# A change to a kernel

A Trainium2 kernel in raw Bass for eight cores. Each change is traced through the code before it is run; then its result is given, and at the end why.

## The inputs

The reference program's inputs, by name, type and shape, before any split over the cores:

~~~text
L0_attn_x: float32 [4, 1024, 128]
L0_attn_ln_w: float32 [128]
L0_attn_ln_b: float32 [128]
L0_attn_W_in: float32 [128, 512]
L0_attn_conv_w: float32 [256, 1, 4]
L0_attn_conv_b: float32 [256]
L0_attn_W_xproj: float32 [256, 136]
L0_attn_W_dt: float32 [8, 256]
L0_attn_b_dt: float32 [256]
L0_attn_A_log: float32 [256, 64]
L0_attn_D: float32 [256]
L0_attn_W_out: float32 [256, 128]
L0_ffn_wqkv: float32 [2, 128, 1536]
L0_ffn_q_scale: float32 [2, 64]
L0_ffn_k_scale: float32 [2, 64]
L0_ffn_wo: float32 [2, 512, 128]
L0_ffn_ln_g: float32 [2, 128]
L0_ffn_ln_b: float32 [2, 128]
L0_ffn_w1: float32 [2, 128, 682]
L0_ffn_b1: float32 [2, 682]
L0_ffn_w2: float32 [2, 341, 128]
L0_ffn_b2: float32 [2, 128]
L0_c: float32 [4, 128]
L0_wmod: float32 [128, 768]
~~~

## The kernel

This version passes the check below. Parts that the changes do not touch are left out, as marked.

~~~python
from contextlib import ExitStack
import numpy as np
import concourse.bass as bass
from concourse import mybir
F32 = mybir.dt.float32
BF16 = mybir.dt.bfloat16
ALU = mybir.AluOpType
ACT = mybir.ActivationFunctionType
AX = mybir.AxisListType.X
P = 128
BATCHES = 4
CORES = 8
PARTS = CORES // BATCHES
L = 1024
BANK = 512
NC2 = L // BANK
D = 128
HALVES = 2
DI = HALVES * P
NS = 64
TAPS = 4
RANK = D // 16
GRP = 32
NG = 2 * NS // GRP
LAYERS = 2
HEADS = 8
DH = 64
WIN = 64
PAIRS = HEADS // 2
INNER = HEADS * DH
HID = int(D * 4 * 2 / 3)
FB = 3
FROWS = [min(P, HID - P * f) for f in range(FB)]
OWN = 9 * WIN
REACH = LAYERS * (WIN + 2)
HALO = 4
LIVE = OWN + HALO
WARM = L - LIVE
OFF = L - OWN
LW = LIVE // NC2
KEPT = L - OWN
assert OWN - REACH + HALO >= KEPT and LIVE % NC2 == 0
AW = OWN + WIN
CW = AW // NC2
A0 = L - AW
NWIN = OWN // WIN
CWIN = CW // WIN
ATILES = AW // P
BLOCKS = 2 * PAIRS
SQUARES = 2 * PAIRS
STEPS = NC2 * BLOCKS
CCOLS = [(WIN - HALO, CW), (CW, AW)]
FCOLS = [(WIN, CW), (CW, AW)]
TILES = BANK // P
T_BLOCKS = 4
T_PAIRS = T_BLOCKS // 2
TURNED = T_BLOCKS * P
UPRIGHT = LIVE - TURNED
T0 = L - TURNED
ROWS_B = 4
C_PIECES = 8
C_PIECE = NS // C_PIECES
EARLY = (BANK - HALVES * UPRIGHT) // HALVES
STATES = 3
WARM_UPS = 12
TURNS = 4
DA_BANK = 4
HT_BANK = 3
SPANS = [(0, slice(0, BANK)), (0, slice(BANK, L)), (1, slice(0, L))]
UP_BANK = 2
EPS = 1e-5
GELU = "gelu_and_others"
EXP = "exp_and_others"
LOG = "natural_log"
SILU = "silu_and_others"
LOG_EXP = "natural_log_exp_and_others"
LN2 = float(np.log(2.0))
NORM_SHIFT = 20
LN_SLACK = 2e-7
class Steps:
    def __init__(self, eng, sem):
        self.eng, self.sem, self.k = eng, sem, 0
    def done(self, inst):
        inst.then_inc(self.sem, 1)
        self.k += 1
        return self.k
    def wait(self, k=None):
        self.eng.wait_ge(self.sem, self.k if k is None else k)
FFN_IN_ATTN = {7: [("wo", 0, 0)], 8: [("dev", 0, 0)], 9: [("var", 0, 0)], 11: [("norm", 0, 0)]}
FFN_BETWEEN = [[("ag", 0, 0), ("wo", 1, 0), ("ag", 0, 1), ("ag", 0, 2), ("dev", 1, 0), ("w2", 0, 0), ("var", 1, 0)],
               [("ag", 0, 0), ("wo", 1, 0), ("ag", 0, 1), ("dev", 1, 0), ("ag", 0, 2), ("var", 1, 0), ("w2", 0, 0)]]
FFN_IN_PROJ = {0: [("norm", 1, 0)], 1: [("ag", 1, 0)], 3: [("ag", 1, 1)], 4: [("ag", 1, 2)], 6: [("w2", 1, 0)]}
VALUES_AT = {8: (0, 1), 9: (2,), 10: (3,), 11: (4,)}
ACT_NORM_AT = 8
DVE_NORM_AT = {9: (0, 1), 10: (2, 3)}
QUERY_NORMS_AT = 12
INV_AT = {12: (0, 1), 13: (2, 3)}
SCALED_AT = {13: (0, 1), 14: (2, 3)}
LATE_INV_AT = {1: range(0, 4)}
PREPARE_AT = range(11, 17)
WO_BANKS = (5, 4)
W2_BANKS = (3, 5)
def row_banks(ch, f, last):
    return (0, 1) if f == 1 and (ch == 0 or last) else (6, 7)
VECS = {"ln_w": 1, "ln_b": 1, "c": 1, "flag": 1, "conv_b": HALVES, "b_dt": HALVES, "D": HALVES, "qk": 4 * LAYERS,
        "ln_g": LAYERS, "ln_b2": LAYERS, "b2": LAYERS, "b1": 2 * FB * LAYERS}
def adaln_block(nc, x, vecs, W_in, conv_w, W_xproj, W_dt, A_log, W_out, wqkv, wo, w1, w2, wmod,
                k_ident, k_centre, k_heads, k_spread, k_mask, k_tables, out):
    b_rows = nc.dram_tensor("b_rows", (NS, L), F32, kind="Internal").ap()
    c_rows = nc.dram_tensor("c_rows", (NS, UPRIGHT), F32, kind="Internal").ap()
    with ExitStack() as ctx:
        def sb(name, shape, dt=F32):
            return ctx.enter_context(nc.sbuf_tensor(name, shape, dt))
        def sem(name):
            return ctx.enter_context(nc.semaphore(name))
        ps = ctx.enter_context(nc.psum_tensor("ps", [P, 8, BANK], F32))
        def banks(first, n=NC2, rows=slice(0, P)):
            return ps[rows, first:first + n, :].rearrange("p a b -> p (a b)")
        ident = sb("ident", [P, P])
        ident16 = sb("ident16", [P, P], BF16)
        centre = sb("centre", [P, P])
        mean_col = sb("mean_col", [P, 1])
# ... lines 123 to 144 left out
        unhead = sb("unhead", [P, P])
        mask = sb("mask", [P, 2, BANK], BF16)
        ARENA = 35700
        arena = sb("arena", [P, ARENA])
        used = [0]
        def carve(n):
            a = arena[:, used[0]:used[0] + n]
            used[0] += n
            assert used[0] <= ARENA, used[0]
            return a
        def carve3(a, n):
            return carve(a * n).rearrange("p (a n) -> p a n", a=a)
# ... lines 157 to 165 left out
        A = carve3(HALVES, NS)
# ... lines 167 to 191 left out
        LN_WIDTHS = (BANK, BANK, CW)
        N_SCALED = 6
        def decay(m):
            return banks(DA_BANK + NC2 * m)
        def blocks_of(width):
            return [min(c, width - P) for c in range(0, width, P)]
        def pair_of(k):
            return slice(2 * k, 2 * k + 2)
        def layer_weights(take):
            return {"qkv": take(3 * INNER), "rot": take(2 * INNER), "o": take(PAIRS * D), "1": take(2 * HID),
                    "2": take(FB * D), "tables": take(4 * AW)}
# ... lines 203 to 205 left out
        def take_first(n):
            taken[0] += n
            return first_weights[:, taken[0] - n:taken[0]]
# ... lines 209 to 232 left out
        fdev, fsq = lnB[:, 0:CW], lnB[:, BANK:BANK + CW]
        names = """consts_in centre_in x0_in x1_in vecs_in warm_up mod_in mamba_in attn_in silu_c mod_ps mod_sb consts_ok prep_ok a_ok
            ln_dev ln_sq ln_var_ps ln_eps ln_rstd ln_bc ln_kept hres_ok gate_ok xn_ok xi_ps conv_ok xc_ps z_ps u_ok zs_ok
            wxt_ps wxt_ok wstep_ps wstep_ok bc_ps bc_ok b_out c_out dt_ps sp_abs sp_y sp_t sp_relu sp_ok du_ok up_free up_acc
            ct_ps ct_ok dbu_ok dbp_ok tail_ok da_ok h_ok hc_ok y_acc ht_ps ht_ok yt_acc y_up gated gated_t back_ps gated_up
            mix_ps x1_ok batch_ok
            ident16_ok qbd_ok w0_in w1_in w0_ok w1_ok hs_ok v_ps v_ok v_moved qk_ps sq_ok ss_ps halves_ok raw_ok
            norm_log norm_exp norm_min inv_ps qcol_ps q_ok k_ok
            sim_ps max_ok exp_ok sum_ok rsum_ok prob_ok pt_ps pt_ok o_ps o_ok wo_ps attn_ok fs_ok
# ... lines 242 to 256 left out
        def layer_loads(l):
            full = (FB - 1) * P
            return [(w_qkv[l], wqkv[l]), (tables[l], k_tables),
                    (w_o[l], wo[l].rearrange("(a p) n -> p a n", p=P)), (w_1[l], w1[l]),
                    (w_2[l][:, 0:FB - 1, :], w2[l, 0:full].rearrange("(a p) n -> p a n", p=P)),
                    (w_2[l][0:FROWS[-1], FB - 1, :], w2[l, full:HID])]
        N_LOADS = len(layer_loads(0))
        weights_in, weights_ok = [s["w0_in"], s["w1_in"]], [s["w0_ok"], s["w1_ok"]]
        def head_halves(w):
            return w[:, 0:2 * INNER].rearrange("p (h a d) -> p h a d", a=2, d=DH // 2)
        def table(act, name):
            act.sem_inc(s["marks"], 1)
            act.preload_act_table_set(name)
# ... lines 270 to 278 left out
            for dst, src in layer_loads(0):
                sp.dma_start(dst, src).then_inc(weights_in[0], 16)
            sp.dma_start(heads[:], k_heads).then_inc(s["consts_in"], 16)
            def b_load(G):
                sp.dma_start(B_row[G % ROWS_B], b_rows[G:G + 1].broadcast_to([P, L])).then_inc(b_in[G % ROWS_B], 16)
            sp.wait_ge(s["bc_ok"], NC2)
            sp.dma_start(b_rows, bc[0:NS]).then_inc(s["b_out"], 16)
            sp.dma_start(c_rows, bc[NS:2 * NS, WARM:T0]).then_inc(s["c_out"], 16)
            sp.wait_ge(s["b_out"], 16)
            def c_load(k):
                states = slice(k * C_PIECE, (k + 1) * C_PIECE)
                sp.dma_start(C_up[:, states, :], c_rows[states].unsqueeze(0).broadcast_to([P, C_PIECE, UPRIGHT]))\
                    .then_inc(c_in[k], 16)
            for G in range(2):
                b_load(G)
            sp.wait_ge(s["c_out"], 16)
            c_load(0)
            for G in range(2, ROWS_B):
                b_load(G)
            for G in range(ROWS_B, NS):
                sp.wait_ge(s["dbu_ok"], G - ROWS_B + 1)
                sp.wait_ge(s["dbp_ok"], HALVES * (G - ROWS_B + 1))
                b_load(G)
                if G % C_PIECE == ROWS_B and G // C_PIECE + 1 < C_PIECES:
                    c_load(G // C_PIECE + 1)
            sp.wait_ge(s["batch_ok"], NC2)
            for dst, src in layer_loads(1):
                sp.dma_start(dst, src).then_inc(weights_in[1], 16)
            for l in range(LAYERS):
                sp.wait_ge(s["v_ok"], ATILES * (l + 1) + 2)
                sp.dma_start(vtok[0:WIN, 1:NWIN:2, :], vtok[WIN:P, 0:NWIN - 1:2, :]).then_inc(s["v_moved"], 16)
                sp.dma_start(vtok[WIN:P, 1:NWIN:2, :], vtok[0:WIN, 2:NWIN:2, :]).then_inc(s["v_moved"], 16)
            for ch, (c0, c1) in enumerate(FCOLS):
                sp.wait_ge(s["end_ok"], ch + 1)
                sp.dma_start(out[:, c0 - WIN:c1 - WIN], xT[:, A0 + c0:A0 + c1]).then_inc(s["stored"], 16)
            sp.wait_ge(s["stored"], 16 * NC2)
        @block.tensor
        def _(pe):
            def variances(bank, squares, t0, width):
                for t, c in enumerate(blocks_of(width)):
                    mm = pe.matmul(ps[:, bank, t:t + 1], squares[:, t0 + c:t0 + c + P], mean_col[:], start=True, stop=True)
                return mm
            def on_all_rows(bank, ch, width):
                for t in range(len(blocks_of(width))):
                    n = min(P, width - t * P)
                    mm = pe.matmul(ps[:, bank, t * P:t * P + n], rstd[:, ch, t:t + 1].broadcast_to([P, P]),
                                   ident[:, P - n:], start=True, stop=True)
                return mm
            def deviations(src, waits):
                for ch in range(NC2):
                    pe.wait_ge(*waits[ch])
                    x_ch = src(ch)
                    pe.matmul(ps[:, 4 + ch, 0:x_ch.shape[1]], centre[:], x_ch, start=True, stop=True)\
                        .then_inc(s["ln_dev"], 1)
            def ln_variances(q):
                for ch in range(NC2):
                    pe.wait_ge(s["ln_sq"], NC2 * q + ch + 1)
                    variances(6 + ch, lnB, ch * BANK, LN_WIDTHS[q]).then_inc(s["ln_var_ps"], 1)
            def ln_roots(q):
                for ch in range(NC2):
                    pe.wait_ge(s["ln_rstd"], NC2 * q + ch + 1)
                    on_all_rows(6 + ch, ch, LN_WIDTHS[q]).then_inc(s["ln_bc"], 1)
            def chunk(ap, ch, width=BANK, first=0):
                return ap[:, first + ch * width:first + (ch + 1) * width]
            for name in ("pt_ps", "o_ps"):
                pe.sem_inc(s[name], 2)
            pe.wait_ge(s["warm_up"], 1)
            for k in range(WARM_UPS):
                pe.matmul(ps[:, 7, :], warm_tile[:, 0:P], warm_tile, start=True, stop=True)
            pe.wait_ge(s["centre_in"], 16)
            deviations(lambda ch: chunk(xT, ch), [(x_in[ch], 16) for ch in range(NC2)])
            ln_variances(0)
            pe.wait_ge(s["silu_c"], 1)
            pe.wait_ge(s["mod_in"], 16 * len(mod_loads))
            for j in range(6):
                mm = pe.matmul(ps[:, 0, j:j + 1], wmod_s[:, j * D:(j + 1) * D], silu_c[:], start=True, stop=True)
            mm.then_inc(s["mod_ps"], 1)
            ln_roots(0)
            deviations(lambda ch: chunk(hres, ch), [(s["hres_ok"], ch + 1) for ch in range(NC2)])
            ln_variances(1)
            ln_roots(1)
            pe.wait_ge(s["mamba_in"], 16 * len(mamba_loads))
            for m in range(HALVES):
                mm = pe.transpose(ps[0:RANK, 0, m * P:(m + 1) * P], w_x[:, m, 0:RANK], ident[:])
            mm.then_inc(s["wxt_ps"], 1)
            def step_weights():
                pe.wait_ge(s["wxt_ok"], 1)
                for m in range(HALVES):
                    mm = pe.matmul(ps[:, 1, m * DI:(m + 1) * DI], w_xT[:, m * P:(m + 1) * P], w_dt[0:RANK, :],
                                   start=True, stop=True, skip_group_check=True)
                mm.then_inc(s["wstep_ps"], 1)
            pe.wait_ge(s["prep_ok"], 1)
            for ch in range(NC2):
                pe.wait_ge(s["xn_ok"], ch + 1)
                pe.matmul(ps[:, 2 + ch, :], w_in[:, P:DI], chunk(xn, ch, first=TAPS - 1), start=True, stop=True)\
                    .then_inc(s["xi_ps"], 1)
                if ch == 0:
                    step_weights()
            pe.wait_ge(s["wstep_ok"], 1)
            for ch in range(NC2):
                for k in range(TAPS):
                    mm = pe.matmul(ps[:, ch, :], w_taps[:, k, :], chunk(xn, ch, first=k),
                                   start=(k == 0), stop=(k == TAPS - 1))
                mm.then_inc(s["xc_ps"], 1)
            pe.wait_ge(s["conv_ok"], 1)
            def raw_steps(m, ch):
                for k in (1, 0):
                    mm = pe.matmul(ps[:, 2 - 2 * m + ch, :], w_step[:, k, m * P:(m + 1) * P], chunk(u[:, k, :], ch),
                                   start=(k == 1), stop=(k == 0), skip_group_check=True)
                return mm
            pe.wait_ge(s["u_ok"], 2)
            raw_steps(0, 0).then_inc(s["dt_ps"], 1)
            pe.wait_ge(s["u_ok"], 3)
            raw_steps(0, 1).then_inc(s["dt_ps"], 1)
            raw_steps(1, 0)
            raw_steps(1, 1).then_inc(s["dt_ps"], 1)
            def bc_rows(ch):
                for m in range(HALVES):
                    mm = pe.matmul(ps[:, 4 + ch, :], w_x[:, m, RANK:], chunk(u[:, m, :], ch),
                                   start=(m == 0), stop=(m == HALVES - 1))
                mm.then_inc(s["bc_ps"], 1)
            pe.wait_ge(s["ln_kept"], NC2 * 2)
            for ch in range(NC2):
                bc_rows(ch)
            pe.wait_ge(s["ln_bc"], NC2 * 2)
            pe.wait_ge(s["xn_ok"], NC2)
            for b in range(T_BLOCKS):
                block_of = slice(TAPS - 1 + T0 + b * P, TAPS - 1 + T0 + (b + 1) * P)
                mm = pe.matmul(ps[:, 6 + b // 2, b % 2 * DI:(b % 2 + 1) * DI], xn[:, block_of], w_in[:, DI:],
                               start=(b % 2 == 0), stop=True, skip_group_check=True)
            mm.then_inc(s["z_ps"], 1)
            pe.wait_ge(s["bc_ok"], NC2)
            for m in range(HALVES):
                mm = pe.matmul(ps[:, 4, m * UPRIGHT:(m + 1) * UPRIGHT], w_in[:, DI + m * P:DI + (m + 1) * P],
                               xn[:, TAPS - 1 + WARM:TAPS - 1 + T0], start=(m == 0), stop=True, skip_group_check=True)
            mm.then_inc(s["z_ps"], 1)
            for b in range(T_BLOCKS):
                for m in range(HALVES):
                    mm = pe.matmul(ps[:, 5, b * NS:(b + 1) * NS], u[:, m, T0 + b * P:T0 + (b + 1) * P],
                                   w_x[:, m, RANK + NS:], start=(b == 0 and m == 0), stop=(m == HALVES - 1),
                                   skip_group_check=True)
            mm.then_inc(s["ct_ps"], 1)
            pe.wait_ge(s["up_free"], 1)
            for m in range(HALVES):
                mm = pe.matmul(ps[:, UP_BANK, m * UPRIGHT:(m + 1) * UPRIGHT], diagD[:, m, :], u[:, m, WARM:T0],
                               start=(m == 0), stop=False, skip_group_check=True)
            mm.then_inc(s["up_acc"], 1)
            pe.wait_ge(s["up_free"], HALVES)
            for b in range(T_BLOCKS):
                for m in range(HALVES):
                    mm = pe.matmul(ps[:, b // 2, b % 2 * DI + m * P:b % 2 * DI + (m + 1) * P],
                                   u[:, m, T0 + b * P:T0 + (b + 1) * P], diagD[:, m, :],
                                   start=(b % 2 == 0 and m == 0), stop=False, skip_group_check=True)
            mm.then_inc(s["y_acc"], 1)
            def turn_pair(G, k):
                bank = ps[:, HT_BANK if G < NS - 1 or k == 0 else 6, :]
                pe.wait_ge(s["h_ok"], HALVES * (G + 1))
                if G or k:
                    if G < NS - 1 or k == 0:
                        pe.wait_ge(s["ht_ok"], T_PAIRS * G + k)
                for b in range(2):
                    for m in range(HALVES):
                        tokens = slice(UPRIGHT + (2 * k + b) * P, UPRIGHT + (2 * k + b + 1) * P)
                        mm = pe.transpose(bank[:, b * DI + m * P:b * DI + (m + 1) * P], hst[G % STATES][:, m, tokens],
                                          ident[:])
                mm.then_inc(s["ht_ps"], 1)
            def sum_pair(G, k):
                pe.wait_ge(s["ht_ok"], T_PAIRS * G + k + 1)
                pe.matmul(ps[:, k, :], ident[:], turned_C[(T_PAIRS * G + k) % TURNS], start=False, stop=False,
                          skip_group_check=True).then_inc(s["yt_acc"], 1)
            def sum_upright(G):
                pe.wait_ge(s["hc_ok"], G + 1)
                pe.wait_ge(s["dbu_ok"], min(G + 5, NS))
                pe.matmul(ps[:, UP_BANK, 0:HALVES * UPRIGHT], ident[:], up_C[G % 2].rearrange("p a n -> p (a n)"),
                          start=False, stop=False, skip_group_check=True).then_inc(s["y_up"], 1)
            for G in range(NS):
                turn_pair(G, 0)
                if G:
                    sum_pair(G - 1, 1)
                    sum_upright(G - 1)
                turn_pair(G, 1)
                sum_pair(G, 0)
            sum_pair(NS - 1, 1)
            sum_upright(NS - 1)
            pe.wait_ge(s["h_ok"], HALVES * NS)
            for k in range(T_PAIRS):
                pe.wait_ge(s["gated_t"], k + 1)
                for b in range(2):
                    for m in range(HALVES):
                        mm = pe.transpose(ps[:, 7 - 4 * k, m * DI + b * P:m * DI + (b + 1) * P],
                                          gated_t[:, 2 * k + b, m * P:(m + 1) * P], ident[:])
                mm.then_inc(s["back_ps"], 1)
            for ch in range(NC2):
                pe.wait_ge(s["gated"], ch + 1)
                if ch == 0:
                    pe.wait_ge(s["gated_up"], 1)
                for m in range(HALVES):
                    mm = pe.matmul(ps[:, 4 + ch, 0:LW], w_out[:, m, :], chunk(zs[:, m, :], ch, LW),
                                   start=(m == 0), stop=(m == HALVES - 1))
                mm.then_inc(s["mix_ps"], 1)
            deviations(lambda ch: chunk(xT, ch, CW, A0), [(s["x1_ok"], ch + 1) for ch in range(NC2)])
            ln_variances(2)
            ln_roots(2)
            def project(l, st):
                ch, j = st // BLOCKS, st % BLOCKS
                c0, c1 = CCOLS[ch]
                col = (j // PAIRS) * INNER + (j % PAIRS) * P
                if j == 0:
                    pe.wait_ge(s["hs_ok"], NC2 * l + ch + 1)
                if j == 1 and l:
                    pe.wait_ge(s["f_out"], NC2 * (l - 1) + ch + 2)
                pe.wait_ge(s["halves_ok"], STEPS * l + st + 1)
                bank = 2 * (st % 2)
                pe.matmul(ps[:, bank, 0:c1 - c0], w_qkv[l][:, col:col + P], hs[:, c0:c1], start=True, stop=True)
                pe.matmul(ps[:, bank + 1, 0:c1 - c0], w_rot[l][:, col:col + P], hs[:, c0:c1],
                          start=True, stop=True).then_inc(s["qk_ps"], 1)
            def values(l, t):
                n = ATILES * l + t
                pe.wait_ge(s["v_ok"], n + 1)
                pe.matmul(ps[:, 6 + n % 2, :], hs[:, t * P:(t + 1) * P], w_qkv[l][:, 2 * INNER:],
                          start=True, stop=True).then_inc(s["v_ps"], 1)
            def norms(l, st):
                ch, kind = st // BLOCKS, st % BLOCKS // PAIRS
                first = st - st % PAIRS
                pe.wait_ge(s["sq_ok"], STEPS * l + first + PAIRS + 2)
                width = CCOLS[ch][1] - CCOLS[ch][0]
                for hp in range(PAIRS):
                    mm = pe.matmul(ps[hp * GRP:(hp + 1) * GRP, 4 + ch, 0:width], heads[:, kind, :],
                                   qsq[:, (first + hp) % SQUARES, 0:width], start=(kind == 0), stop=(kind == 1),
                                   skip_group_check=True)
                mm.then_inc(s["ss_ps"], 1)
            def query_norms(l, ch):
                pe.wait_ge(s["norm_min"], NC2 * l + ch + 1)
                c0 = CCOLS[ch][0]
                for w in range(max(ch * CWIN, 1), (ch + 1) * CWIN):
                    cols = slice(w * WIN - c0, (w + 1) * WIN - c0)
                    for h in range(2):
                        mm = pe.matmul(ps[h * DH:(h + 1) * DH, 4 + ch, w % CWIN * PAIRS:(w % CWIN + 1) * PAIRS],
                                       ninv[:, cols], ident[:, h:P:GRP],
                                       start=True, stop=True)
                mm.then_inc(s["qcol_ps"], 1)
            def inverse(l, f):
                ch, hp = f // PAIRS, f % PAIRS
                pe.wait_ge(s["norm_min"], NC2 * l + ch + 1)
                rows = slice(hp * GRP, (hp + 1) * GRP)
                if f > 1:
                    pe.wait_ge(s["k_ok"], NC2 * PAIRS * l + f)
                else:
                    pe.wait_ge(s["v_ok"], ATILES * (l + 1) + 2)
                width = CCOLS[ch][1] - CCOLS[ch][0]
                pe.matmul(ps[:, 6 + f % 2, 0:width], unhead[rows, :], ninv[rows, 0:width],
                          start=True, stop=True).then_inc(s["inv_ps"], 1)
            def scores(l, w):
                n = NWIN * l + w
                pe.wait_ge(s["exp_ok"], n + 1)
                if w < 2:
                    pe.wait_ge(s["halves_ok"], STEPS * l + STEPS - 2 + n % 2 + 3)
                if (w + 1) % CWIN in (0, 1):
                    pe.wait_ge(s["k_ok"], PAIRS * (NC2 * l + (w + 1) // CWIN + 1) + 1)
                pe.matmul(ps[:, n % 2, :], ident16[:], mask[:, min(w, 1), :], start=True, stop=False,
                          skip_group_check=True)
                for hp in range(PAIRS):
                    mm = pe.matmul(ps[:, n % 2, hp * P:(hp + 1) * P], qbd[:, hp, w + 1, :],
                                   kT[:, hp, w * WIN:(w + 2) * WIN], start=False, stop=True, skip_group_check=True)
                mm.then_inc(s["sim_ps"], 1)
            def turn(l, w):
                n = NWIN * l + w
                pe.wait_ge(s["prob_ok"], n + 3)
                pe.wait_ge(s["pt_ok"], n + 1)
                for hp in range(PAIRS):
                    mm = pe.transpose(ps[:, 2 + n % 2, hp * P:(hp + 1) * P], pr[:, n % 2, hp * P:(hp + 1) * P], ident[:])
                mm.then_inc(s["pt_ps"], 1)
            def weigh(l, w):
                n = NWIN * l + w
                pe.wait_ge(s["pt_ok"], n + 3)
                if w % 2:
                    pe.wait_ge(s["v_moved"], 32 * (l + 1))
                pe.wait_ge(s["o_ok"], n + 1)
                for hp in range(PAIRS):
                    for h in range(2):
                        head = slice(hp * P + h * DH, hp * P + (h + 1) * DH)
                        mm = pe.matmul(ps[h * DH:(h + 1) * DH, 4, hp * WIN:(hp + 1) * WIN], vtok[:, w, head],
                                       pT[:, n % 2, head], start=True, stop=True, skip_group_check=True)
                mm.then_inc(s["o_ps"], 1)
            def ffn(l, what, ch, f):
                K = NC2 * l + ch
                c0, c1 = FCOLS[ch]
                width = c1 - c0
                if what == "wo":
                    pe.wait_ge(s["o_ok"], NWIN * l + c1 // WIN)
                    if K and ch == 0:
                        pe.wait_ge(s["f_in"], K)
                    for hp in range(PAIRS):
                        mm = pe.matmul(ps[:, WO_BANKS[ch], 0:width], w_o[l][:, hp, :], oT[:, hp, c0 - WIN:c1 - WIN],
                                       start=(hp == 0), stop=(hp == PAIRS - 1))
                    mm.then_inc(s["wo_ps"], 1)
                if what == "dev":
                    pe.wait_ge(s["fs_ok"], K + 1)
                    if ch:
                        pe.wait_ge(s["f_in"], K)
                    else:
                        pe.wait_ge(s["attn_ok"], K + 1)
                    pe.matmul(ps[:, 5, 0:width], centre[:], fs[:, c0:c1], start=True, stop=True).then_inc(s["f_dev"], 1)
                if what == "var":
                    pe.wait_ge(s["f_sq"], K + 1)
                    pe.wait_ge(s["f_kept"], K + 1)
                    variances(5, fsq, 0, width).then_inc(s["f_var"], 1)
                if what == "norm":
                    pe.wait_ge(s["f_rstd"], K + 1)
                    on_all_rows(5, ch, width).then_inc(s["f_bc"], 1)
                if what == "ag":
                    rows, o = FROWS[f], f * P
                    a_bank, g_bank = row_banks(ch, f, l == LAYERS - 1)
                    pe.wait_ge(s["f_in"], K + 1)
                    if f == 0 and K:
                        if K <= NC2 * (LAYERS - 1):
                            pe.wait_ge(s["f_out"], K + 1)
                        else:
                            pe.wait_ge(s["end_ok"], K - NC2 * (LAYERS - 1))
                    apart = row_banks(ch, 1, l == LAYERS - 1) != row_banks(ch, 0, l == LAYERS - 1)
                    before = f - 1 if apart else f
                    if before > 0:
                        pe.wait_ge(s["ff_ok"], FB * K + before)
                    pe.matmul(ps[0:rows, a_bank, 0:width], w_1[l][:, o:o + rows], fin[:, c0:c1], start=True, stop=True)
                    pe.matmul(ps[0:rows, g_bank, 0:width], w_1[l][:, HID + o:HID + o + rows], fin[:, c0:c1],
                              start=True, stop=True).then_inc(s["ag_ps"], 1)
                if what == "w2":
                    for k, rows in enumerate(FROWS):
                        pe.wait_ge(s["ff_ok"], FB * K + k + 1)
                        mm = pe.matmul(ps[:, W2_BANKS[ch], 0:width], w_2[l][0:rows, k, :], abuf[0:rows, k, 0:width],
                                       start=(k == 0), stop=(k == FB - 1))
                    mm.then_inc(s["w2_ps"], 1)
            pe.wait_ge(s["attn_in"], 32)
            pe.wait_ge(s["consts_in"], 16)
            pe.wait_ge(s["ident16_ok"], 1)
            for l in range(LAYERS):
                pe.wait_ge(weights_in[l], 16 * N_LOADS)
                pe.wait_ge(weights_ok[l], N_SCALED)
                for st in range(STEPS + 1):
                    if st < STEPS:
                        project(l, st)
                    for f in INV_AT.get(st, ()):
                        inverse(l, f)
                    for t in VALUES_AT.get(st, ()):
                        values(l, t)
                    if st and st % PAIRS == 0:
                        norms(l, st - 1)
                    if st == QUERY_NORMS_AT:
                        query_norms(l, 0)
                    for piece in FFN_IN_PROJ.get(st, ()):
                        if l:
                            ffn(l - 1, *piece)
                scores(l, 0)
                for g in range(NWIN + 3):
                    if g + 1 < NWIN:
                        scores(l, g + 1)
                    if 2 <= g < NWIN + 2:
                        turn(l, g - 2)
                    for piece in FFN_IN_ATTN.get(g, ()):
                        ffn(l, *piece)
                    if g >= 3:
                        weigh(l, g - 3)
                    if g == min(LATE_INV_AT):
                        query_norms(l, 1)
                    for j in LATE_INV_AT.get(g, ()):
                        inverse(l, PAIRS + j)
                for piece in FFN_BETWEEN[l]:
                    ffn(l, *piece)
            for pieces in FFN_IN_PROJ.values():
                for piece in pieces:
                    ffn(LAYERS - 1, *piece)
        @block.scalar
        def _(act):
            own = Steps(act, s["act_step"])
            def ln_squares(q):
                width = LN_WIDTHS[q]
                for ch in range(NC2):
                    act.wait_ge(s["ln_dev"], NC2 * q + ch + 1)
                    act.activation(lnB[:, ch * BANK:ch * BANK + width], ps[:, 4 + ch, 0:width],
                                   ACT.Square).then_inc(s["ln_sq"], 1)
            def ln_eps(q):
                tiles = len(blocks_of(LN_WIDTHS[q]))
                for ch in range(NC2):
                    act.wait_ge(s["ln_var_ps"], NC2 * q + ch + 1)
                    act.activation(ln_var[:, ch, 0:tiles], ps[:, 6 + ch, 0:tiles], ACT.Identity, bias=epsv[:, 0:1]).then_inc(s["ln_eps"], 1)
            act.dma_start(centre[:], k_centre).then_inc(s["centre_in"], 16)
            act.dma_start(vec_s[:], vecs).then_inc(s["vecs_in"], 16)
            act.wait_ge(s["vecs_in"], 16)
            act.activation(silu_c[:], at["c"], ACT.Silu).then_inc(s["silu_c"], 1)
            act.wait_ge(s["consts_ok"], 1)
            for q in range(2):
                ln_squares(q)
                ln_eps(q)
            act.wait_ge(s["wxt_ps"], 1)
            act.copy(w_xT, ps[0:RANK, 0, 0:DI]).then_inc(s["wxt_ok"], 1)
            act.wait_ge(s["wstep_ps"], 1)
            act.copy(w_step.rearrange("p a n -> p (a n)"), ps[:, 1, 0:HALVES * DI]).then_inc(s["wstep_ok"], 1)
            for m, src, cols, ready in ((0, ps[:, 0, :], slice(0, BANK), (s["xc_ps"], 1)),
                                        (1, u[:, 1, :], slice(0, L), (s["conv_ok"], 1)),
                                        (0, ps[:, 1, :], slice(BANK, L), (s["xc_ps"], 2))):
                act.wait_ge(*ready)
                act.activation(u[:, m, cols], src, ACT.Silu, bias=at["conv_b"][:, m:m + 1]).then_inc(s["u_ok"], 1)
            table(act, EXP)
            for k, (m, cols) in enumerate(SPANS):
# ... lines 683 to 708 left out
            def decays(G, m):
                if G:
                    act.wait_ge(s["h_ok"], HALVES * (G - 1) + m + 1)
                act.activation(decay(m), steps[:, m, :], ACT.Exp, scale=A[:, m, G:G + 1]).then_inc(s["da_ok"], 1)
            def turned_outputs(G, k):
                n = T_PAIRS * G + k
                bank = ps[:, HT_BANK if G < NS - 1 or k == 0 else 6, :]
                act.wait_ge(s["ht_ps"], n + 1)
                if n >= TURNS:
                    act.wait_ge(s["yt_acc"], n - TURNS + 1)
                for b in range(2):
                    o = act.activation(turned_C[n % TURNS][:, b * DI:(b + 1) * DI], bank[:, b * DI:(b + 1) * DI], ACT.Copy,
                                       scale=C_cols[:, 2 * k + b, G:G + 1])
                o.then_inc(s["ht_ok"], 1)
# ... lines 723 to 744 left out
            def squares(l, st):
                n = STEPS * l + st
                act.wait_ge(s["qk_ps"], n + 1)
                if n >= SQUARES:
                    act.wait_ge(s["ss_ps"], (n - SQUARES) // PAIRS + 1)
                width = CCOLS[st // BLOCKS][1] - CCOLS[st // BLOCKS][0]
                act.activation(qsq[:, st % SQUARES, 0:width], ps[:, 2 * (st % 2), 0:width], ACT.Square).then_inc(s["sq_ok"], 1)
            def value_copy(l, t):
                n = ATILES * l + t
                act.wait_ge(s["v_ps"], n + 1)
                act.copy(vtok[:, 2 * t, :], ps[:, 6 + n % 2, :]).then_inc(s["v_ok"], 1)
            def norm_roots(l, ch):
                K, width = NC2 * l + ch, CCOLS[ch][1] - CCOLS[ch][0]
                act.wait_ge(s["ss_ps"], 2 * (K + 1))
                if K:
                    act.wait_ge(s["norm_min"], K)
                    act.wait_ge(s["qcol_ps"], K)
                    act.wait_ge(s["inv_ps"], PAIRS * K)
                act.activation(nlog[:, 0:width], ps[:, 4 + ch, 0:width], ACT.Ln, scale=float(2 ** NORM_SHIFT),
                               bias=epsv[:, 2:3]).then_inc(s["norm_log"], 1)
                act.wait_ge(s["norm_log"], K + 1)
                act.activation(ninv[:, 0:width], nlog[:, 0:width], ACT.Exp, scale=-0.5,
                               bias=epsv[:, 3:4]).then_inc(s["norm_exp"], 1)
            def exps(l, w):
                n = NWIN * l + w
                act.wait_ge(s["max_ok"], n + 1)
                act.wait_ge(s["prob_ok"], n + 1)
                for hp in range(PAIRS):
                    cols = slice(hp * P, (hp + 1) * P)
                    e = act.activation(ex[:, n % 2, cols], ps[:, n % 2, cols], ACT.Exp, bias=nmax[:, n % 2, hp:hp + 1],
                                       scale=qinv[:, w + 1, hp:hp + 1])
                e.then_inc(s["exp_ok"], 1)
            def turned(l, w):
                n = NWIN * l + w
                act.wait_ge(s["pt_ps"], n + 3)
                act.wait_ge(s["o_ps"], n + 1)
                act.copy(pT[:, n % 2, :], ps[:, 2 + n % 2, :]).then_inc(s["pt_ok"], 1)
            def ffn(l, what, ch, f):
                K = NC2 * l + ch
# ... lines 784 to 798 left out
            def prepare_weights(l, part):
                if part == 0:
                    act.wait_ge(weights_in[l], 16 * N_LOADS)
                if part < 2:
                    act.copy(head_halves(w_rot[l])[:, :, part, :], head_halves(w_qkv[l])[:, :, 1 - part, :])\
                        .then_inc(weights_ok[l], 1)
                else:
                    t = part - 2
                    act.activation(tables[l][:, t, :], tables[l][:, t, :], ACT.Copy, scale=qv[:, l, t:t + 1])\
                        .then_inc(weights_ok[l], 1)
# ... lines 809 to 842 left out
        def _(dve):
            own = Steps(dve, s["vec_step"])
            def ln_cols(q, ch):
                return slice(ch * BANK, ch * BANK + LN_WIDTHS[q])
            def ln_keep(q):
                width = LN_WIDTHS[q]
                for ch in range(NC2):
                    dve.wait_ge(s["ln_sq"], NC2 * q + ch + 1)
                    dve.tensor_copy(lnA[:, ln_cols(q, ch)], ps[:, 4 + ch, 0:width]).then_inc(s["ln_kept"], 1)
# ... lines 852 to 904 left out
            dve.sem_inc(s["prep_ok"], 1)
            dve.tensor_copy(ident16[:], ident[:]).then_inc(s["ident16_ok"], 1)
            ln_keep(1)
            ln_end(1, xn[:, TAPS - 1:], at["ln_w"], at["ln_b"], "xn_ok", off=OFF)
# ... lines 909 to 919 left out
            def series(k):
                m, cols = SPANS[k]
                y, t = spY[:, m, cols], spT[:, m, cols]
                dve.wait_ge(s["sp_t"], k + 1)
                own.done(dve.tensor_tensor(t, t, y, ALU.mult))
                own.wait()
                own.done(dve.scalar_tensor_tensor(t, t, -0.5, y, ALU.add, ALU.mult))
                own.wait()
                own.done(dve.scalar_tensor_tensor(t, t, 1.0, y, ALU.add, ALU.mult))
            def step_sizes(m):
                t = spT[:, m, :]
                dve.wait_ge(s["sp_ok"], m + 1)
                own.done(dve.scalar_tensor_tensor(t, spL[:, m, :], -LN_SLACK, t, ALU.add, ALU.max))
                own.wait()
                raw = banks(2 - 2 * m)
                dve.wait_ge(s["sp_relu"], m + 1)
                dve.tensor_tensor(delta_w[:, m, :], raw[:, 0:WARM], t[:, 0:WARM], ALU.add)
                own.done(dve.tensor_tensor(steps[:, m, WARM:], raw[:, WARM:], t[:, WARM:], ALU.add))
                own.wait()
                dve.sem_inc(s["up_free"], 1)
            def tails(m):
                last = WARM - 1
                dve.memset(steps[:, m, last:WARM], 0.0)
                dve.tensor_tensor_scan(steps[:, m, last - 1::-1], epsv[:, 1:2].broadcast_to([P, last]),
                                       delta_w[:, m, last:0:-1], 0.0, ALU.mult, ALU.add).then_inc(s["tail_ok"], 1)
            def step_inputs(m):
                for d, first, last in ((delta_w[:, m, :], 0, WARM), (steps[:, m, WARM:OFF], WARM, OFF)):
                    dve.scalar_tensor_tensor(du[:, m, first:last], d, at["flag"], u[:, m, first:last], ALU.mult, ALU.mult)
                dve.tensor_tensor(du[:, m, OFF:], steps[:, m, OFF:], u[:, m, OFF:], ALU.mult).then_inc(s["du_ok"], 1)
# ... lines 949 to 962 left out
            def early(G):
                dve.wait_ge(b_in[G % ROWS_B], 16 * (G // ROWS_B + 1))
                if G == 2:
                    dve.wait_ge(s["y_acc"], 1)
                if G > 4:
                    dve.wait_ge(s["y_up"], G - 4)
                row = B_row[G % ROWS_B][:, 0:EARLY].unsqueeze(1).broadcast_to([P, HALVES, EARLY])
                dve.tensor_tensor(dBu[G % 3][:, :, 0:EARLY], du_ps, row, ALU.mult).then_inc(s["dbu_ok"], 1)
            def reduce(G, m):
                dve.wait_ge(s["dbu_ok"], G + 1)
                dve.wait_ge(s["dbp_ok"], HALVES * G + m + 1)
                dve.wait_ge(s["da_ok"], HALVES * G + m + 1)
                warm = dBu[G % 3][:, m, 0:WARM]
                return own.done(dve.scalar_tensor_tensor(warm, decay(m)[:, 0:WARM], 1.0, warm, ALU.mult, ALU.mult,
                                                         accum_out=start[:, G % 2, m:m + 1]))
            def scan(G, m, summed):
                own.wait(summed)
                if G >= STATES:
                    dve.wait_ge(s["ht_ps"], T_PAIRS * (G - STATES + 1))
                    dve.wait_ge(s["hc_ok"], G - STATES + 1)
                dve.tensor_tensor_scan(hst[G % STATES][:, m, :], decay(m)[:, WARM:], dBu[G % 3][:, m, WARM:],
                                       start[:, G % 2, m:m + 1], ALU.mult, ALU.add).then_inc(s["h_ok"], 1)
# ... lines 985 to 1018 left out
            def shifted(ch, make, dst, inc):
                c0, c1 = ch
                make(dst[0:DH, c0:c1], slice(0, DH), c0, c1)
                last = min(c1, AW - 1)
                make(dst[DH:P, c0 + 1:last + 1], slice(DH, P), c0, last).then_inc(s[inc], 1)
# ... lines 1024 to 1029 left out
                def scaled_norm(out, rows, a, b):
                    at0 = ch * BANK - ch * CW
                    if a < WIN:
                        dve.tensor_scalar(out[:, 0:WIN - a], lnA[rows, at0 + a:at0 + WIN], early_mod[rows, 1:2],
                                          early_mod[rows, 0:1], ALU.mult, ALU.add)
                        out, a = out[:, WIN - a:], WIN
                    return dve.tensor_scalar(out, lnA[rows, at0 + a:at0 + b], mod[rows, 4:5], mod[rows, 3:4],
                                             ALU.mult, ALU.add)
                shifted((ch * CW, (ch + 1) * CW), scaled_norm, hs, "hs_ok")
                scaled_norm(hf[:, ch * CW:(ch + 1) * CW], slice(0, P), ch * CW, (ch + 1) * CW).then_inc(s["batch_ok"], 1)
            def second_heads(n):
                return n // BLOCKS * PAIRS + min(n % BLOCKS, PAIRS) if n > 0 else 0
# ... lines 1042 to 1069 left out
            def second_head(l, st):
                ch, j = st // BLOCKS, st % BLOCKS
                q0, (c0, c1) = FCOLS[ch][0], CCOLS[ch]
                rows, win = slice(DH, P), "p (w i) -> p w i"
                dve.wait_ge(s["qbd_ok"], 1)
                dve.wait_ge(s["halves_ok"], STEPS * l + st + 3)
                dve.tensor_tensor(qbd[rows, j, q0 // WIN:c1 // WIN, WIN:],
                                  qcos[rows, st % 2, q0 - c0:c1 - c0].rearrange(win, i=WIN),
                                  qsin[rows, st % 2, q0 - c0:c1 - c0].rearrange(win, i=WIN), ALU.add).then_inc(s["q_ok"], 1)
            def query_norms(l, ch):
                dve.wait_ge(s["qcol_ps"], NC2 * l + ch + 1)
                w0, w1 = max(ch * CWIN, 1), (ch + 1) * CWIN
                own.done(dve.tensor_copy(qinv[:, w0:w1, :], ps[:, 4 + ch, (w0 - ch * CWIN) * PAIRS:CWIN * PAIRS]
                                         .rearrange("p (w a) -> p w a", a=PAIRS)))
            def scaled(l, f):
                ch, hp = f // PAIRS, f % PAIRS
                c0, c1 = CCOLS[ch]
                dve.wait_ge(s["inv_ps"], NC2 * PAIRS * l + f + 1)
                dve.wait_ge(s["raw_ok"], STEPS * l + ch * BLOCKS + PAIRS + hp + 3)
                kk = kT[:, hp, c0:c1]
                dve.tensor_tensor(kk, kk, ps[:, 6 + f % 2, 0:c1 - c0], ALU.mult).then_inc(s["k_ok"], 1)
            def row_max(l, w):
                n = NWIN * l + w
                dve.wait_ge(s["sim_ps"], n + 1)
                m = nmax[:, n % 2, :]
                own.done(dve.tensor_reduce(m, ps[:, n % 2, :].rearrange("p (a j) -> p a j", j=P), AX, ALU.max,
                                           negate=True))
                own.wait()
                dve.tensor_tensor(m, m, qinv[:, w + 1, :], ALU.mult).then_inc(s["max_ok"], 1)
            def row_sum(l, w):
                n = NWIN * l + w
                dve.wait_ge(s["exp_ok"], n + 3)
                dve.tensor_reduce(ssum[:, n % 2, :], ex[:, n % 2, :].rearrange("p (a j) -> p a j", j=P),
                                  AX, ALU.add).then_inc(s["sum_ok"], 1)
            def row_rec(l, w):
                n = NWIN * l + w
                dve.wait_ge(s["sum_ok"], n + 1)
                dve.wait_ge(s["prob_ok"], n + 1)
                dve.reciprocal(srec[:, n % 2, :], ssum[:, n % 2, :]).then_inc(s["rsum_ok"], 1)
            def head_out(l, w):
                dve.wait_ge(s["o_ps"], NWIN * l + w + 3)
                dve.tensor_copy(oT[:, :, w * WIN:(w + 1) * WIN],
                                ps[:, 4, 0:PAIRS * WIN].rearrange("p (a i) -> p a i", i=WIN)).then_inc(s["o_ok"], 1)
            def ffn(l, what, ch, f):
                K = NC2 * l + ch
# ... lines 1115 to 1118 left out
                    def attended(out, rows, a, b):
                        return dve.tensor_tensor(out, hf[rows, a:b], ps[rows, WO_BANKS[ch], a - c0:b - c0], ALU.add)
# ... lines 1121 to 1157 left out
                        def layer_out(out, rows, a, b):
                            return dve.scalar_tensor_tensor(out, ps[rows, W2_BANKS[ch], a - c0:b - c0],
                                                            at["b2"][rows, l:l + 1], hf[rows, a:b], ALU.add, ALU.add)
# ... lines 1161 to 1210 left out
        def _(pool):
            def layer_norm(q):
                tiles = len(blocks_of(LN_WIDTHS[q]))
                for ch in range(NC2):
                    pool.wait_ge(s["ln_eps"], NC2 * q + ch + 1)
                    pool.tensor_tensor(rstd[:, ch, 0:tiles], ln_var[:, ch, 0:tiles],
                                       minus_half[:, 0:1].broadcast_to([P, tiles]), ALU.pow)\
                        .then_inc(s["ln_rstd"], 1)
            pool.memset(minus_half[:], -0.5).then_inc(s["pool_step"], 1)
            pool.wait_ge(s["pool_step"], 1)
            pool.wait_ge(s["mod_in"], 16 * len(mod_loads))
            pool.dma_start(unhead[:], k_spread).then_inc(s["attn_in"], 16)
            pool.dma_start(mask[:], k_mask).then_inc(s["attn_in"], 16)
            for q in range(2):
                layer_norm(q)
# ... lines 1226 to 1240 left out
            def inject(G):
                pool.wait_ge(b_in[G % ROWS_B], 16 * (G // ROWS_B + 1))
                for m in range(HALVES):
                    if G >= 3:
                        pool.wait_ge(s["h_ok"], HALVES * (G - 3) + m + 1)
                    pool.tensor_tensor(dBu[G % 3][:, m, EARLY:], du[:, m, EARLY:], B_row[G % ROWS_B][:, EARLY:], ALU.mult)\
                        .then_inc(s["dbp_ok"], 1)
            def upright_outputs(G):
                if G % C_PIECE == 0:
                    pool.wait_ge(c_in[G // C_PIECE], 16)
                pool.wait_ge(s["h_ok"], HALVES * (G + 1))
                if G >= 2:
                    pool.wait_ge(s["y_up"], G - 1)
                row = C_up[:, G, :].unsqueeze(1).broadcast_to([P, HALVES, UPRIGHT])
                pool.tensor_tensor(up_C[G % 2], hst[G % STATES][:, :, 0:UPRIGHT], row, ALU.mult).then_inc(s["hc_ok"], 1)
# ... lines 1256 to 1285 left out
            def probs(l, w):
                n = NWIN * l + w
                pool.wait_ge(s["rsum_ok"], n + 1)
                pool.wait_ge(s["pt_ps"], n + 1)
                pool.tensor_tensor(pr[:, n % 2, :].rearrange("p (a j) -> p a j", j=P),
                                   ex[:, n % 2, :].rearrange("p (a j) -> p a j", j=P),
                                   srec[:, n % 2, :].unsqueeze(2).broadcast_to([P, PAIRS, P]),
                                   ALU.mult).then_inc(s["prob_ok"], 1)
            def ffn(l, what, ch, f):
                K = NC2 * l + ch
                width = FCOLS[ch][1] - FCOLS[ch][0]
                if what == "var":
                    tiles = len(blocks_of(width))
                    pool.wait_ge(s["f_eps"], K + 1)
                    pool.tensor_tensor(rstd[:, ch, 0:tiles], ln_var[:, ch, 0:tiles],
                                       minus_half[:, 0:1].broadcast_to([P, tiles]), ALU.pow)\
                        .then_inc(s["f_rstd"], 1)
# ... lines 1303 to 1319 left out
def columns(v):
    return np.ascontiguousarray(v.reshape(-1, P).T)
def packed_vectors(a, batch, part):
    half = DH // 2
    qk = []
    for l in range(LAYERS):
        for name in ("L0_ffn_q_scale", "L0_ffn_k_scale"):
            v = a[name][l]
            qk += [np.tile(v, 2), np.tile(np.concatenate([v[half:], v[:half]]), 2)]
# ... lines 1329 to 1337 left out
def constants(part):
# ... lines 1339 to 1350 left out
    usual, first = np.concatenate([prev, own], 1), np.concatenate([np.full_like(own, no), own], 1)
    mask = np.stack([np.concatenate([usual if part else first] * PAIRS, 1), np.concatenate([usual] * PAIRS, 1)], 1)
    mask = np.concatenate([mask, mask], 0).astype(np.float32)
    half = np.arange(0, DH, 2, dtype=np.float32)
    freq = np.float32(1.0) / np.float32(10000.0) ** (half / np.float32(DH))
# ... lines 1356 to 1364 left out
    tables = np.concatenate([tables, tables], 0).astype(np.float32)
    return {"k_ident": ident, "k_centre": centre, "k_heads": heads, "k_spread": spread, "k_mask": mask,
            "k_tables": tables}
def kernel(**inputs):
# ... lines 1369 to 1385 left out
    args = [nc.dram_tensor(n, v.shape, mybir.dt.from_np(v.dtype), kind="ExternalInput").ap()
            for n, v in maps[0].items()]
    y = nc.dram_tensor("out_y", (D, OWN), F32, kind="ExternalOutput").ap()
# ... lines 1389 to 1400 left out
~~~

## The check

Each version is built for the chip and then run in the instruction-level simulator with its race detector on. The run must end, and the outputs must be finite and agree with the reference within bounds. A version can fail by a data race, a semaphore race, a deadlock, NaN or inf, wrong values, a read of memory that it has not written, or a refusal by the build. The simulator fills memory that was never written with NaN and refuses most reads of bytes that still belong to an earlier tile. The race detector takes semaphore waits and drains, with what follows from them, as order. Queue order serves between TensorE's matmuls and transposes, except in the row-tile case below; on another engine it does not order a compute instruction's write after an earlier compute instruction's read, whatever the distance. It also counts as data races, when nothing orders them, two engines on one PSUM bank and 32-partition quadrant, reads included; two matmuls from different row tiles of one tiling mode into one bank and quadrant; and two Pool instructions in which different Q7 cores both read or both write the same 16 partitions, the cores being counted from each operand's start partition. A wait on an engine's compute instruction covers its earlier compute instructions. Most reads of SBUF or PSUM bytes last written under another tensor's name are refused, padding included.

## Change 1, to the kernel above

~~~diff
--- before.py
+++ after.py
@@ -476,9 +476,18 @@
                     mm = pe.matmul(ps[:, 4 + ch, 0:LW], w_out[:, m, :], chunk(zs[:, m, :], ch, LW),
                                    start=(m == 0), stop=(m == HALVES - 1))
                 mm.then_inc(s["mix_ps"], 1)
+            def keep_awake(n):
+                for k in range(n):
+                    pe.matmul(ps[:, 3, :], ident16[:], mask[:, 0, :], start=True, stop=True, skip_group_check=True)
+            pe.wait_ge(s["attn_in"], 32)
+            pe.wait_ge(s["ident16_ok"], 1)
+            keep_awake(2)
             deviations(lambda ch: chunk(xT, ch, CW, A0), [(s["x1_ok"], ch + 1) for ch in range(NC2)])
+            keep_awake(1)
             ln_variances(2)
+            keep_awake(4)
             ln_roots(2)
+            keep_awake(5)
             def project(l, st):
                 ch, j = st // BLOCKS, st % BLOCKS
                 c0, c1 = CCOLS[ch]
~~~

### Trace

1. The diff has one hunk, on the TensorE queue between the `mix_ps` loop and `project`.
   - `keep_awake(n)` is defined: n matmuls of `ident16[:]` by `mask[:, 0, :]` into `ps[:, 3, :]`, start and stop both True, no increment.
   - Two waits are added: `attn_in` for 32 and `ident16_ok` for 1.
   - Calls of 2, 1, 4 and 5 are placed before `deviations`, before `ln_variances(2)`, before `ln_roots(2)` and after it: 12 matmuls.

2. Operands. `ident16` is [128, 128] BF16, `mask` is [128, 2, 512] BF16, so the moving operand is [128, 512] and the output is 512 fp32 columns. That is 2 KiB, exactly one bank, which is the limit the Trainium skill gives for one matmul on its PSUM page. `scores` issues the same pair with `ident16[:], mask[:, min(w, 1), :]`, so dtypes and shapes are in use already.

3. Are the operands written by then? `pool.dma_start(unhead[:], k_spread)` and `pool.dma_start(mask[:], k_mask)` each add 16 to `attn_in`; both must land for 32, so no partial count passes. `ident16` comes from `dve.tensor_copy(ident16[:], ident[:]).then_inc(s["ident16_ok"], 1)`. Both waits stand before `keep_awake(2)`, and both tensors are separate `sb` allocations outside the arena. Nothing is read unwritten.

4. Can the moved waits block? Pool issues the two DMAs after `mod_in` only, ahead of `layer_norm(q)` for q = 0 and 1. PE has already passed `ln_roots(1)`, which needs those layer norms. DVE issues the `ident16` copy before `ln_keep(1)`, and PE has already waited for `ln_kept` at 4. Both producers are therefore issued without needing anything PE does later. The old waits for 32 and 1 before the layer loop remain and are simply met; neither semaphore is cleared in printed lines.

5. Who last used bank 3 before `keep_awake(2)`? `HT_BANK = 3` holds turned states. At G = 63, k = 0 uses bank 3 and k = 1 uses bank 6. ACT reads in `turned_outputs` and increments `ht_ok`; `sum_pair(63, 0)` waits for 127 and `sum_pair(63, 1)` for 128. ACT is finished with those reads. The earlier `raw_steps(0, ch)` results in banks 2 and 3 were drained under `up_free`, awaited at 2.

6. The back transposes use `ps[:, 7 - 4 * k, ...]`: k = 0 bank 7, k = 1 bank 3. Could their reader still be in bank 3 when the first keep-awake matmul starts? The reader is among lines left out. `LIVE` is 580, `UPRIGHT` 68, `LW` 290. The k = 1 pair is the last 256 tokens, columns 324 to 580 of `zs`. The ch = 1 mix matmul reads columns 290 to 580, after `pe.wait_ge(s["gated"], 2)`. Columns 324 to 580 can only come out of bank 3, so the reads precede the wait's release if the matmul is fed correctly. The new matmuls are queued behind that wait. The suspicion closes on `pe.wait_ge(s["gated"], ch + 1)` at ch = 1.

7. Does another engine touch bank 3 in the window up to `project`? The mix result and deviations are in banks 4 and 5, variances and broadcasts in 6 and 7, and `gated_up` concerns `UP_BANK` 2. `ln_squares`, `ln_eps` and `ln_keep` address 4 + ch and 6 + ch. No printed reader of bank 3 lies there.

8. Next use of bank 3: `project(0, 1)` has `bank = 2`, writing 2 and 3 with start=True. Both are TensorE writes on the whole 128-row tile, so queue order serves. Readers follow `qk_ps`, incremented by that later matmul. The attention use (`2 + n % 2`) and `W2_BANKS[0]` = 3 come later still. The warm-up matmuls likewise have no increment, and none is needed here.

9. Accumulation bits: start=True clears bits in bank 3 only. Open groups at that point were in banks 0, 1 and 2; the mix groups in 4 and 5 have stopped. `deviations` writes 4 and 5 with start=True, so no partial sum is disturbed.

10. Values: the product in bank 3 is never consumed, and `project` overwrites the columns that are read (width 256 at ch = 0: `CW` 320 less 60 is 260). The mask must be finite since `scores` multiplies it by the same identity, with zeros. No non-finite product arises from it.

11. Column widths: 260 of 512 columns are rewritten, leaving stale but written mask values in 260 to 511, which printed matmul readers never take.

12. Weighing: no fault was met. The riskiest access is the first write of bank 3 after the k = 1 back transposes, closed by the `gated` wait for 2; the unseen reader is the remaining doubt. The forecast is a pass.

Verdict before the run: it passes the check (chance of passing: 94 in 100).

### Result

The version passed the check. It also gave the right result on a Trainium2 chip.

## Why change 1 passed

A near version failed with a semaphore race:

~~~text
SemaphoreRace: PE (I-1657) waits for semaphore $108 attn_in >= 16, which can be met by Pool (I-5666) (incremented it to 16) and also by Pool (I-5667) (incremented it to 32): on hardware the wait may pass after either.
~~~

From that version to this one:

~~~diff
--- before.py
+++ after.py
@@ -480,5 +480,5 @@
                 for k in range(n):
                     pe.matmul(ps[:, 3, :], ident16[:], mask[:, 0, :], start=True, stop=True, skip_group_check=True)
-            pe.wait_ge(s["attn_in"], 16)
+            pe.wait_ge(s["attn_in"], 32)
             pe.wait_ge(s["ident16_ok"], 1)
             keep_awake(2)
~~~

The easiest place to break was the first read of `mask`, now made early by `keep_awake(2)`. Pool loads `unhead` and then `mask`, and both DMAs raise the same semaphore: `pool.dma_start(mask[:], k_mask).then_inc(s["attn_in"], 16)`. The line that keeps it right is `pe.wait_ge(s["attn_in"], 32)`: only both full increments reach 32.

The near version differs in that line alone, waiting for 16. Its message says the wait "can be met by Pool (I-5666)", which brought the count to 16, "and also by Pool (I-5667)", which brought it to 32. These are the two loads, the only printed lines that raise `attn_in`. The rule comes from the message, and the Trainium skill's DMA page supports it: with two DMAs in flight on one semaphore, a partial count does not say which bytes have landed. At 16, `mask` need not be there. A chip run of the near version is not run.

Bank 3 holds as well. The matmuls queue behind the mix matmuls and their `gated` waits. `project(0, 1)` later rewrites the bank with start=True on the same queue, and the reader of its product there is left out.

The trace in hindsight. Step 3 decided it: 32 needs both loads, which the near version's message confirms.

Step 4 has a false detail: "after `mod_in` only". Pool first also waits with `pool.wait_ge(s["pool_step"], 1)`, for its own memset. That needs nothing from PE, so its conclusion stands. Step 10 also has a false number, "width 256 at ch = 0": `CCOLS[0]` runs from 60 to 320, so the width is 260, as its own subtraction and step 11 give; 256 is the width of `FCOLS[0]`. Its conclusion stands.

Step 6 rested on left-out lines: the reader of the back transposes was inferred from `gated`. Step 10 inferred a finite mask, with `constants` partly left out. The pass settles both doubts for the simulator, and the chip gave the right result.

To carry over. When a change reads a DMA-loaded tensor earlier, list every DMA that raises the awaited semaphore and check that the wait asks for their full sum, not one share of it, unless it counts the tensor's own load and each increment it leaves out is ordered after the wait or after those it counts. For filler matmuls, also check who last read the PSUM bank and who next starts it.
